# A change to a kernel

A Trainium2 kernel in raw Bass. Each change is traced through the code before it is run; then its result is given, and at the end why.

## The inputs

From the reference program:

~~~python
kernel_name = 'mk_flamingo_gated_d4_seqx_r8_9f570c'
~~~

The reference program's inputs, by name, type and shape:

~~~text
x: float32 [4, 512, 128]
ctx_1024: float32 [4, 154, 128]
mask_BxS2_bf1: bool [4, 154]
g_xattn: float32 [4]
g_ffn: float32 [4]
L0_xattn_Wq: float32 [128, 128]
L0_xattn_Wk: float32 [128, 128]
L0_xattn_Wv: float32 [128, 128]
L0_xattn_Wo: float32 [128, 128]
L0_xattn_q_norm_w: float32 [8]
L0_xattn_k_norm_w: float32 [8]
L0_ffn_gate_w: float32 [128, 8]
L0_ffn_gate_b: float32 [8]
L0_ffn_w1: float32 [8, 128, 512]
L0_ffn_b1: float32 [8, 512]
L0_ffn_w2: float32 [8, 512, 128]
L0_ffn_b2: float32 [8, 128]
L1_xattn_Wq: float32 [128, 1024]
L1_xattn_bq: float32 [1024]
L1_xattn_Wk: float32 [128, 1024]
L1_xattn_bk: float32 [1024]
L1_xattn_Wv: float32 [128, 1024]
L1_xattn_bv: float32 [1024]
L1_xattn_Wo: float32 [1024, 128]
L1_xattn_bo: float32 [128]
L1_xattn_ln_gamma: float32 [128]
L1_xattn_ln_beta: float32 [128]
L1_ffn_gate_w: float32 [128, 8]
L1_ffn_gate_up_w: float32 [8, 128, 512]
L1_ffn_down_w: float32 [8, 256, 128]
L2_xattn_Wq: float32 [128, 128]
L2_xattn_bq: float32 [128]
L2_xattn_Wk: float32 [128, 128]
L2_xattn_bk: float32 [128]
L2_xattn_Wv: float32 [128, 128]
L2_xattn_bv: float32 [128]
L2_xattn_Wo: float32 [128, 128]
L2_xattn_bo: float32 [128]
L2_ffn_w_ln1: float32 [128]
L2_ffn_Wq: float32 [128, 1024]
L2_ffn_Wkva: float32 [128, 48]
L2_ffn_Wkvb: float32 [16, 512]
L2_ffn_Wo: float32 [1024, 128]
L2_ffn_w_ln2: float32 [128]
L2_ffn_Wgate: float32 [128, 8]
L2_ffn_expert_bias: float32 [8]
L2_ffn_Wg: float32 [8, 128, 64]
L2_ffn_Wu: float32 [8, 128, 64]
L2_ffn_Wd: float32 [8, 64, 128]
L2_ffn_sWg: float32 [1, 128, 64]
L2_ffn_sWu: float32 [1, 128, 64]
L2_ffn_sWd: float32 [1, 64, 128]
L3_xattn_wq: float32 [8, 8]
L3_xattn_bq: float32 [8]
L3_xattn_wk: float32 [8, 8]
L3_xattn_bk: float32 [8]
L3_xattn_wv: float32 [8, 8]
L3_xattn_bv: float32 [8]
L3_xattn_wo: float32 [128, 128]
L3_xattn_bo: float32 [128]
L3_ffn_gate_w: float32 [16, 128]
L3_ffn_w_gate_up: float32 [16, 128, 128]
L3_ffn_w_down: float32 [16, 64, 128]
L3_ffn_shared_w_gate: float32 [352, 128]
L3_ffn_shared_w_up: float32 [352, 128]
L3_ffn_shared_w_down: float32 [128, 352]
L3_ffn_shared_gate_w: float32 [1, 128]
~~~

## The kernel

This version passes the check below. Parts that the changes do not touch are left out, as marked.

~~~python
from contextlib import ExitStack
import concourse.bass as bass
from concourse import mybir
import numpy as np
F32 = mybir.dt.float32
BF16 = mybir.dt.bfloat16
U8 = mybir.dt.uint8
ALU = mybir.AluOpType
ACT = mybir.ActivationFunctionType
X_AXIS = mybir.AxisListType.X
P = 128
D = 128
B = 4
SEQ = 512
# ... lines 15 to 18 left out
H = 16
# ... lines 20 to 23 left out
class Core:
    def __init__(self, nc, ctx):
# ... lines 26 to 39 left out
        self.quad = self.sb("quad", [P, 4])
# ... lines 41 to 48 left out
        self.psum = ctx.enter_context(nc.psum_tensor("psum", [P, 8, 512], F32))
# ... lines 50 to 53 left out
def setup(core, io, loads):
    nc = core.nc
    with ExitStack() as scope:
# ... lines 57 to 65 left out
        with nc.Block() as block:
# ... lines 67 to 75 left out
            def _(pool):
# ... lines 77 to 91 left out
                nc.gpsimd.memset(core.quad[:], 1.0).then_inc(groups, 1)
# ... lines 93 to 100 left out
                nc.gpsimd.affine_select(out=core.quad[:], in_=core.quad[:], compare_op=ALU.is_ge, fill=0.0, base=0,
                                        pattern=[[-32, 4]], channel_multiplier=1).then_inc(groups, 1)
                pool.wait_ge(groups, 6)
                nc.gpsimd.affine_select(out=core.quad[:], in_=core.quad[:], compare_op=ALU.is_ge, fill=0.0, base=31,
                                        pattern=[[32, 4]], channel_multiplier=-1).then_inc(groups, 1)
                pool.wait_ge(groups, 7)
                nc.gpsimd.tensor_copy(core.ot[:], core.quad[:].unsqueeze(2).to_broadcast([P, 4, 8]))
# ... lines 108 to 127 left out
            def _(dve):
# ... lines 129 to 139 left out
                nc.vector.tensor_copy(core.ctxt[:, :, :, 0:CTX - P], by_batch[:, :, P:CTX].unsqueeze(2).to_broadcast([P, B, 4, CTX - P]))
                nc.vector.tensor_scalar(core.ctxp[:, :, 0:CTX], by_batch, 1.0, None, ALU.mult)
class View:
    def __init__(self, ap):
        self.ap = ap
    def __getitem__(self, key):
        return self.ap[key] if key != slice(None) else self.ap
# ... lines 147 to 157 left out
def rows_rstd(core, name, dve_sem, act_sem, rms=False):
# ... lines 159 to 174 left out
def wide_attention(core, L, w, gate, loaded, n_loads, late_loads, slots_out, slots_gate, router):
    nc, psum = core.nc, core.psum
    DK, G = 64, 2
    NG = H // G
# ... lines 179 to 181 left out
    H0, H1, OV, OUT = 4, 5, 6, 7
    scale = float(DK) ** -0.5
    s = {n: nc.alloc_semaphore(f"{L}_{n}") for n in (
        "bq", "pad", "vec", "xn", "xt_ps", "xt", "q_ps", "q", "k_ps", "k", "v_ps", "v", "sc", "mx", "ex", "rs", "nm", "nt",
        "tr", "pt", "tt_ps", "tt", "pv", "o", "op", "yr", "yvar", "ysd", "bo_ps", "bo", "rvar", "rsd", "summed")}
    back = [nc.alloc_semaphore(f"{L}_back{b}") for b in range(B)]
    with ExitStack() as scope:
# ... lines 189 to 194 left out
        vm = sb("vm", [P, 2, H * DK])
        vt = sb("vt", [P, 2, H * DK])
        negmax = sb("negmax", [P, 2, 2, G, 2])
        total = sb("total", [P, 2, G, QT])
        praw = sb("praw", [P, 3, G, QT, CTX])
        pm = sb("pm", [P, 2, G, QT, MAIN])
        pt4 = sb("pt4", [P, 2, QT, 2 * G, 32])
        pT = sb("pT", [P, 3, G, SEQ])
        tT = sb("tT", [P, SEQ])
        oT = sb("oT", [P, 2, SEQ])
        bq = sb("bqs", [P, NG])
        bo = sb("bos", [1, D])
# ... lines 207 to 215 left out
        with nc.Block() as block:
# ... lines 217 to 222 left out
            def _(pool):
# ... lines 224 to 234 left out
                for n in range(NS):
# ... lines 236 to 243 left out
                    nc.gpsimd.tensor_tensor(pm[:, n % 2].rearrange("p j t k -> p (j t) k"),
                                            praw[:, n % 3, :, :, 0:MAIN].rearrange("p j t k -> p (j t) k"),
                                            inv.unsqueeze(2).to_broadcast([P, G * QT, MAIN]), ALU.mult).then_inc(s["nm"], 1)
                    if n >= 4:
                        pool.wait_ge(s["tt_ps"], n // 2 - 1)
                    i0 = G * (n % 2)
                    for j in range(G):
                        ins = nc.gpsimd.tensor_tensor(pt4[:, n // 2 % 2, :, i0 + j, 0:TAIL], praw[:, n % 3, j, :, MAIN:CTX],
                                                      total[:, n % 2, j, :].unsqueeze(2).to_broadcast([P, QT, TAIL]), ALU.mult)
                    ins.then_inc(s["nt"], 1)
            @block.tensor
            def _(pe):
# ... lines 256 to 264 left out
                def keys(b, i, bank):
                    g0, g1 = key_unit(i)
                    for g in range(g0, g1):
                        last = nc.tensor.matmul(psum[:, bank, (g - g0) * CTX:(g - g0 + 1) * CTX], w["wk"][:, g * P:(g + 1) * P],
                                                core.ctxT[:, b * CTX:(b + 1) * CTX], start=True, stop=True)
                    last.then_inc(s["k_ps"], 1)
                def value(b, i, bank):
                    rows = core.ctxT[:, b * CTX:b * CTX + MAIN] if i < 2 else core.ctxt[:, b].rearrange("p j k -> p (j k)")
                    nc.tensor.matmul(psum[:, bank, :], rows, w["wv"][:, (i % 2) * 512:(i % 2 + 1) * 512], start=True, stop=True).then_inc(s["v_ps"], 1)
                def scores(n, u):
                    b, g = n // NG, n % NG
                    if u == 0:
                        pe.wait_ge(s["q"], n + 1)
                        pe.wait_ge(s["k"], 3 * b + g // 3 + 1)
                    if n:
                        pe.wait_ge(s["ex"], G * QT * (n - 1) + QT * u + QT)
                    for x in range(2):
                        t = 2 * u + x
                        for j in range(G):
                            rows = slice(DK * j, DK * j + DK)
                            last = nc.tensor.matmul(psum[:, 2 * u + j, x * CTX:(x + 1) * CTX], qT[rows, g, t * P:(t + 1) * P], kT[rows, g, :],
                                                    start=True, stop=True)
                    last.then_inc(s["sc"], 1)
                def turned(m):
                    pe.wait_ge(s["nm"], m + 1)
                    if m:
                        pe.wait_ge(s["pt"], 2 * m)
                    for j in range(G):
                        for t in range(QT):
                            last = nc.tensor.transpose(psum[:, H0 + j, t * P:(t + 1) * P], pm[:, m % 2, j, t, :], core.ident[:])
                        last.then_inc(s["tr"], 1)
                def tails(m):
                    pe.wait_ge(s["nt"], m + 1)
                    pe.wait_ge(s["pt"], 2 * m + 2)
                    for t in range(QT):
                        last = nc.tensor.transpose(psum[:, H1, t * P:(t + 1) * P], pt4[:, m // 2 % 2, t].rearrange("p i k -> p (i k)"), core.ident[:])
                    last.then_inc(s["tt_ps"], 1)
                def values(m):
                    b, g = m // NG, m % NG
                    pe.wait_ge(s["pt"], 2 * m + 2)
                    pe.wait_ge(s["tt"], m // 2 + 1)
                    if g == 0:
                        pe.wait_ge(s["v"], 4 * (b + 1))
                    if m:
# ... lines 309 to 320 stand in the diff
                    if g == 0 and b:
                        pe.wait_ge(s["yr"], b)
                    for t in range(QT):
                        last = nc.tensor.matmul(psum[:, OUT, t * P:(t + 1) * P], oT[:, m % 2, t * P:(t + 1) * P], w["wo"][:, g * P:(g + 1) * P],
                                                start=(g == 0 and t == 0), stop=False, skip_group_check=True)
                    if g == NG - 1:
                        if b == 0:
                            pe.wait_ge(s["bo"], 1)
                        for t in range(QT):
                            last = nc.tensor.matmul(psum[:, OUT, t * P:(t + 1) * P], core.ones[0:1, :], bo[0:1, :],
                                                    start=False, stop=True, skip_group_check=True)
                    last.then_inc(s["op"], 1)
                pe.wait_ge(loaded, 16 * n_loads)
                for i in range(3):
# ... lines 335 to 352 stand in the diff
                        scores(n, 0)
                    if 0 <= n - 2 < NS:
                        m = n - 2
                        if n - 1 + NG < NS:
                            pe.wait_ge(s["q"], n + NG)
                        if g == 2:
                            pe.wait_ge(s["v"], min(4 * (b + 1), 4 * B))
                        if n < NS:
                            if g == 1 and b:
                                pe.wait_ge(s["v"], 4 * b + 3)
                            if g == 3 and b + 1 < B:
                                pe.wait_ge(s["k"], 3 * (b + 1) + 1)
                            if g == 5 and b + 1 < B:
                                pe.wait_ge(s["v"], 4 * (b + 1) + 1)
                            if g == 6 and b + 1 < B:
                                pe.wait_ge(s["k"], 3 * (b + 1) + 2)
                            if g == 7 and b + 1 < B:
                                pe.wait_ge(s["v"], 4 * (b + 1) + 2)
                            if g == 0:
                                pe.wait_ge(s["k"], 3 * (b + 1))
                        if m >= 2:
                            pe.wait_ge(s["tt"], m // 2)
                        if b == B - 1 and g == 3:
                            pe.wait_ge(router.s["xt"], 1)
                        if b == B - 1 and g == 5:
                            pe.wait_ge(router.s["lg"], 1)
                        turned(m)
                    if n < NS:
                        scores(n, 1)
                    if 0 <= n - 4 < NS:
                        values(n - 4)
                    if n < NS:
                        if b + 1 < B:
                            if n >= 2:
                                pe.wait_ge(s["pt"], 2 * (n - 2) + 1)
                            if n == 1:
                                pe.wait_ge(s["q"], NG + 1)
                            if g == 0:
                                rowsT(b + 1, H0)
                            query(n + NG, H0)
                        elif g in (2, 4):
                            pe.wait_ge(s["pt"], 2 * (n - 2) + 1)
                            if g == 2:
                                router.rowsT(pe, 0, xn[:, 1], H0)
                            else:
                                router.logits(pe, 0, router.xnT, H0)
                    if n >= 3 and n % 2 and n - 2 < NS:
                        tails(n - 2)
                    if n < NS:
                        if n >= 2:
# ... lines 403 to 412 stand in the diff
                    if 0 <= n - 5 < NS:
                        output(n - 5)
            @block.scalar
            def _(act):
                act.wait_ge(loaded, 16 * n_loads)
                nc.scalar.activation(bq[:], w["bq"][:], ACT.Copy, scale=scale).then_inc(s["bq"], 1)
                def rows_root(b):
                    act.wait_ge(s["rvar"], b + 1)
                    own = core.std[:, b * QT:(b + 1) * QT]
                    nc.scalar.activation(own, own, ACT.Sqrt).then_inc(s["rsd"], 1)
                def rowsT(b, bank):
                    act.wait_ge(s["xt_ps"], b + 1)
                    if b:
                        act.wait_ge(s["q_ps"], b * NG)
                    nc.scalar.activation(xnT[:], psum[:, bank, :], ACT.Copy).then_inc(s["xt"], 1)
                def query(m, bank):
                    act.wait_ge(s["q_ps"], m + 1)
                    nc.scalar.activation(qT[:, m % NG, :], psum[:, bank, :], ACT.Identity, scale=scale, bias=bq[:, m % NG:m % NG + 1]).then_inc(s["q"], 1)
                def keys(b, i, bank):
                    g0, g1 = key_unit(i)
                    act.wait_ge(s["k_ps"], 3 * b + i + 1)
                    for g in range(g0, g1):
                        ins = nc.scalar.activation(kT[:, g, :], psum[:, bank, (g - g0) * CTX:(g - g0 + 1) * CTX], ACT.Identity, bias=w["bk"][:, g:g + 1])
                    ins.then_inc(s["k"], 1)
                def exps(n, u):
                    act.wait_ge(s["mx"], 2 * n + u + 1)
                    if u == 0:
                        if n >= 3:
                            act.wait_ge(s["nt"], n - 2)
                        if n >= 2:
                            act.wait_ge(s["nt"], n - 1)
                    for j in range(G):
                        for x in range(2):
                            t = 2 * u + x
                            nc.scalar.activation(praw[:, n % 3, j, t, :], psum[:, 2 * u + j, x * CTX:(x + 1) * CTX], ACT.Exp,
                                                 bias=negmax[:, n % 2, u, j, x:x + 1], accum_out=total[:, n % 2, j, t:t + 1]).then_inc(s["ex"], 1)
                def values(m):
                    act.wait_ge(s["pv"], m + 1)
                    if m >= 2:
                        act.wait_ge(s["op"], m - 1)
                    nc.scalar.activation(oT[:, m % 2, :], psum[:, OV, :], ACT.Copy).then_inc(s["o"], 1)
                def root(b):
                    act.wait_ge(s["yvar"], b + 1)
                    nc.scalar.activation(sdv[:], sdv[:], ACT.Sqrt).then_inc(s["ysd"], 1)
# ... lines 457 to 460 left out
                rowsT(0, OUT)
# ... lines 462 to 470 left out
                        values(n - 4)
                    if n < NS and b + 1 < B:
                        if g == 0:
                            rowsT(b + 1, H0)
                        query(n + NG, H0)
                        if g in (2, 5, 7):
                            keys(b + 1, (2, 5, 7).index(g), H1)
                    if b == B - 1 and g == 2:
                        router.rows_out(act, 0, router.xnT[:], H0)
                    if n == 6:
                        rows_root(2)
                    if g == 6 and b:
                        if b == 1:
                            rows_root(3)
                        root(b - 1)
                        if b == B - 2:
                            router.spread_root(act)
                root(B - 1)
            @block.vector
            def _(dve):
                v = Steps(dve, s["vec"], 0, 0)
                def summed(b):
                    dve.wait_ge(back[b], 16 * 2 * QT)
                    pairs = results[b].rearrange("p (k d) -> p k d", d=D)
                    wt = core.slot_wt[:, b * QT:(b + 1) * QT, :].rearrange("p t r -> p (t r)")
                    v.step(nc.vector.tensor_tensor(pairs, pairs, wt.unsqueeze(2).to_broadcast([P, 2 * QT, D]), ALU.mult))
                    v.done()
                    halves = results[b].rearrange("p (t r d) -> p t r d", r=2, d=D)
                    nc.vector.tensor_tensor(y[:], halves[:, :, 0, :], halves[:, :, 1, :], ALU.add).then_inc(s["summed"], 1)
                    dve.wait_ge(s["summed"], b + 1)
                    update_rows(core, v, b, y[:].rearrange("p t d -> p (t d)"), slots_gate, y, parts, mv)
                    nc.vector.tensor_scalar(core.std[:, b * QT:(b + 1) * QT], core.stat[:, b * QT:(b + 1) * QT, 1], LN_EPS, None, ALU.add).then_inc(s["rvar"], 1)
                def normed(b):
                    dve.wait_ge(s["rsd"], b + 1)
                    v.step(nc.vector.reciprocal(core.rstd[:, b * QT:(b + 1) * QT], core.std[:, b * QT:(b + 1) * QT]))
                    v.done()
                    if b >= 3:
                        dve.wait_ge(s["yr"], b - 2)
                    for t in range(QT):
                        n = b * QT + t
                        ins = nc.vector.tensor_scalar(xn[:, b % 3, t, :], core.resid[:, n, :], core.stat[:, n, 0:1], core.rstd[:, n:n + 1],
                                                      ALU.subtract, ALU.mult)
                    ins.then_inc(s["xn"], 1)
                def value(b, i, bank):
# ... lines 515 to 521 stand in the diff
                    dve.wait_ge(s["sc"], 2 * n + u + 1)
                    nc.vector.tensor_reduce(negmax[:, n % 2, u].rearrange("p j x -> p (j x)").rearrange("p (j x) -> p j x", x=2),
                                            psum[:, 2 * u:2 * u + 2, 0:2 * CTX].rearrange("p j (x k) -> p j x k", x=2),
                                            X_AXIS, ALU.max, negate=True).then_inc(s["mx"], 1)
                def inverted(n):
                    dve.wait_ge(s["ex"], G * QT * (n + 1))
                    nc.vector.reciprocal(total[:, n % 2].rearrange("p j t -> p (j t)"), total[:, n % 2].rearrange("p j t -> p (j t)")).then_inc(s["rs"], 1)
                def turned(m):
                    if m >= 3:
                        dve.wait_ge(s["pv"], m - 2)
                    for j in range(G):
                        dve.wait_ge(s["tr"], 2 * m + j + 1)
                        nc.vector.tensor_copy(pT[:, m % 3, j, :], psum[:, H0 + j, :]).then_inc(s["pt"], 1)
                def tails(m):
                    dve.wait_ge(s["tt_ps"], m // 2 + 1)
                    nc.vector.tensor_copy(tT[:], psum[:, H1, :]).then_inc(s["tt"], 1)
                def finished(b, part):
                    if part == 0:
                        dve.wait_ge(s["op"], NG * (b + 1))
                        nc.vector.tensor_tensor(y[:], psum[:, OUT, :].rearrange("p (t d) -> p t d", d=D), xn[:, b % 3], ALU.add).then_inc(s["yr"], 1)
                        dve.wait_ge(s["yr"], b + 1)
                        for t in range(QT):
                            v.step(nc.vector.bn_stats(parts[:, t, :], y[:, t, :]))
                        v.done()
                        for t in range(QT):
                            v.step(nc.vector.bn_aggr(mv[:, t, :], parts[:, t, :]))
                        v.done()
                        nc.vector.tensor_scalar(sdv[:], mv[:, :, 1], LN_EPS, None, ALU.add).then_inc(s["yvar"], 1)
                    if part == 1:
                        dve.wait_ge(s["ysd"], b + 1)
                        v.step(nc.vector.reciprocal(sdv[:], sdv[:]))
                        v.done()
                        for t in range(QT):
                            v.step(nc.vector.tensor_scalar(y[:, t, :], y[:, t, :], mv[:, t, 0:1], sdv[:, t:t + 1], ALU.subtract, ALU.mult))
                        v.done()
                        v.step(nc.vector.tensor_tensor(y[:], y[:], w["gamma"][:].unsqueeze(1).to_broadcast([P, QT, D]), ALU.mult))
                        v.done()
                        v.step(nc.vector.tensor_tensor(y[:], y[:], w["beta"][:].unsqueeze(1).to_broadcast([P, QT, D]), ALU.add))
                        v.done()
                    if part == 2:
                        add_rows(core, v, b, y[:].rearrange("p t d -> p (t d)"), gate, y)
# ... lines 563 to 574 stand in the diff
                        maxima(n, 0)
                    if 0 <= n - 1 < NS:
                        inverted(n - 1)
                    if 0 <= n - 2 < NS:
                        turned(n - 2)
                    if n < NS:
                        maxima(n, 1)
# ... lines 582 to 590 stand in the diff
                        if b == B - 2:
                            router.spread(dve, v)
                    if n == 2:
                        summed(2)
                    if n == 7:
                        normed(2)
                    if n == 11:
                        summed(3)
                    if n == 15:
                        normed(3)
                    if b and g == 7 and b < B:
                        finished(b - 1, 1)
                    if b >= 2 and g == 0:
                        finished(b - 2, 2)
                    if b == B - 1 and g == 1:
                        dve.wait_ge(s["xt_ps"], 2)
                        router.front_first(dve, v, xn[:, 1])
                    if b == B - 1 and g in (4, 5):
                        router.best(dve, v, 0, g - 4, H0)
                finished(B - 1, 0)
                finished(B - 1, 1)
                finished(B - 1, 2)
def add_rows(core, v, b, src, gate, new, base=None):
    rb = core.resid[:, bass.ds(b * QT, QT), :].rearrange("p t d -> p (t d)") if base is None else base
    v.step(core.nc.vector.scalar_tensor_tensor(out=new[:].rearrange("p t d -> p (t d)"), in0=src,
                                               scalar=1.0 if gate is None else core.gate[:, gate:gate + 1],
                                               in1=rb, op0=ALU.mult, op1=ALU.add))
    v.done()
def keep_rows(core, v, b, new, parts, mv, dest=None):
    nc = core.nc
    rb = (dest or core.resid)[:, bass.ds(b * QT, QT), :].rearrange("p t d -> p (t d)")
    for t in range(QT):
        v.step(nc.vector.bn_stats(parts[:, t, :], new[:, t, :]))
    v.done()
    v.step(nc.vector.tensor_scalar(rb, new[:].rearrange("p t d -> p (t d)"), 1.0, None, ALU.mult))
    for t in range(QT):
        v.step(nc.vector.bn_aggr(mv[:, t, :], parts[:, t, :]))
    v.done()
    v.step(nc.vector.tensor_scalar(core.stat[:, bass.ds(b * QT, QT), :], mv[:], 1.0, None, ALU.mult))
    v.done()
def update_rows(core, v, b, src, gate, new, parts, mv):
    add_rows(core, v, b, src, gate, new)
    keep_rows(core, v, b, new, parts, mv)
NK = 5
# ... lines 635 to 638 left out
def narrow_attention(core, L, w, gate, kind, loaded, n_loads, late_loads=(), router=None, dispatch=None):
    nc, psum = core.nc, core.psum
    rope, masked, plain = kind == "rope", kind == "mask", kind == "plain"
    DK, NG, QB = 8, 4, 3
# ... lines 643 to 645 left out
    LANES, OUT, SUMS = 2, 6, 7
    scale = 128.0 ** -0.5 if plain else float(DK) ** -0.5
    s = {n: nc.alloc_semaphore(f"{L}_{n}") for n in (
        "prep", "k_zero", "q_ones", "vz_zero", "bvb", "made", "stats", "sd", "vec", "xn", "xt_ps", "xt", "q_ps", "rms_s", "rms_v",
        "q_raw", "k_raw", "v_ps", "vz", "vt", "q_f", "k_f", "qt_ps", "kt_ps", "qc", "kc", "pen_ps", "pen",
        "bias_ps", "bias", "biased", "sc", "mx", "mt_ps", "mrow", "s2", "pt", "pv", "ov", "on", "out", "added")}
# ... lines 652 to 655 left out
    with ExitStack() as scope:
# ... lines 657 to 665 left out
        vt = sb("vt", [P, B, NG, NG, DK])
        negmax = sb("negmax", [P, 2, 2, NG, 2 * QT])
        mrow = sb("mrow", [2 * NG, 2, SEQ])
        pT = sb("pT", [P, 2 * NG, SEQ])
# ... lines 670 to 714 left out
        with nc.Block() as block:
            @block.sync
            def _(sp):
# ... lines 718 to 721 left out
                def queries_in(f):
# ... lines 723 to 729 left out
                    if f >= QB:
                        sp.dma_start(q4[9:128:32, f % QB, :, :], core.ones[0:1, 0:64].unsqueeze(1).to_broadcast([1, 128, 64])).then_inc(q_in[f], 16)
# ... lines 732 to 742 left out
                sp.dma_start(k4[9:128:32, :, :, :], core.ones[0:1, 0:80].unsqueeze(1).to_broadcast([1, 128, 80])).then_inc(pen_in, 16)
# ... lines 744 to 768 left out
            def _(pool):
                pool.wait_ge(loaded, 16 * n_loads)
                if plain:
                    hm = core.hmask[:].rearrange("p (c j) -> p c j", c=NG).unsqueeze(3).to_broadcast([P, NG, NG, DK])
                    for dst, src in ((wkp[:].rearrange("p j d c -> p c j d"), w["wk"]), (wqp[:].rearrange("p j d c -> p c j d"), w["wq"]),
                                     (wvb[:].rearrange("p (c j) d -> p c j d", c=NG), w["wv"])):
                        nc.gpsimd.tensor_tensor(dst, src[:].unsqueeze(1).unsqueeze(1).to_broadcast([P, NG, NG, DK]), hm, ALU.mult).then_inc(s["prep"], 1)
# ... lines 776 to 785 left out
                if not rope:
                    pool.wait_ge(s["bias"], 2)
                    for b in range(B):
                        pool.wait_ge(s["xn"], b + 1)
                        rows = core.resid[:, b * QT:(b + 1) * QT, :]
                        nc.gpsimd.tensor_tensor(rows, rows, gbo[:].unsqueeze(1).to_broadcast([P, QT, D]), ALU.add).then_inc(s["biased"], 1)
            @block.tensor
            def _(pe):
# ... lines 794 to 821 left out
                def keysT(f, bank):
                    pe.wait_ge(s["k_f"], (2 if masked else 4) * (f + 1))
                    pe.wait_ge(s["vt"], f + 1)
# ... lines 825 to 832 left out
                def first_scores(m):
# ... lines 834 to 838 left out
                    if m == 1:
                        pe.wait_ge(s["vt"], B)
# ... lines 841 to 847 left out
                    for k in range(count):
                        c, t = 2 * half + (off + k) // QT, (off + k) % QT
                        for j in range(NG):
                            rows = slice(32 * j, 32 * j + 32)
# ... lines 852 to 856 left out
                def scores(f, i0, i1):
                    if f >= B:
                        return
                    for i in range(i0, i1):
# ... lines 861 to 877 left out
                        for k in range(count):
                            c, t = 2 * half + (off + k) // QT, (off + k) % QT
                            for j in (2 * h, 2 * h + 1):
                                rows = slice(32 * j, 32 * j + 32)
# ... lines 882 to 884 left out
                def max_rows(p):
                    pe.wait_ge(s["mx"], UNITS // 2 * (p + 1))
                    cols = negmax[:, p // 2 % 2, p % 2].rearrange("p j e -> p (j e)").rearrange("p (x t) -> p t x", t=QT)
                    for t in range(QT):
                        last = nc.tensor.transpose(psum[0:2 * NG, 0, t * P:(t + 1) * P], cols[:, t, :], core.ident[:])
                    last.then_inc(s["mt_ps"], 1)
                def scoresT(b, c):
# ... lines 892 to 896 left out
                    for x in (range(c, c + 1) if c < NG else range(NG)):
                        for j in range(NG):
                            rows = slice(32 * j, 32 * j + 32)
# ... lines 900 to 908 left out
                def products(b, c):
# ... lines 910 to 913 left out
                    if c == 0:
                        pe.wait_ge(s["vz"], b + 1)
                        pe.wait_ge(s["vt"], b + 1)
# ... lines 917 to 920 left out
                    for j in range(NG):
                        x = c * P + 32 * j
                        nc.tensor.matmul(psum[32 * j:32 * j + 32, OUT, :], vz[:, b, x:x + 32] if c < NG else vt[:, b, j].rearrange("p c d -> p (c d)"),
                                         pT[:, (n % 2) * NG + j, :], start=(c == 0), stop=(c == NG))
                def sums(b, c):
# ... lines 926 to 930 left out
                    for j in range(NG):
                        last = nc.tensor.matmul(psum[32 * j:32 * j + 32, SUMS, :], core.oz[:, c, :] if c < NG else core.ot[:].rearrange("p c d -> p (c d)"),
                                                pT[:, (n % 2) * NG + j, :], start=(c == 0), stop=(c == NG))
                    last.then_inc(s["pv"], 1)
                def output(b):
# ... lines 936 to 942 left out
                    for t in range(QT):
                        pe.wait_ge(s["on"], 2 * b + t // 2 + 1)
                        last = nc.tensor.matmul(psum[:, 1, t * P:(t + 1) * P], oT[:, t * P:(t + 1) * P], w["wo"][:], start=True, stop=True)
# ... lines 946 to 973 left out
                if not rope:
                    pe.wait_ge(s["mx"], UNITS)
                    pe.wait_ge(s["bvb"], 1)
                    nc.tensor.matmul(psum[:, OUT, 0:D], bvb[:], w["wo"][:], start=True, stop=True).then_inc(s["bias_ps"], 1)
# ... lines 978 to 1044 left out
            def _(act):
                def filled(x):
                    nc.scalar.activation(q4[:, x].rearrange("p c q -> p (c q)"), core.oneb[:, 0:1].to_broadcast([P, NG * SEQ]), ACT.Copy).then_inc(s["q_ones"], 1)
# ... lines 1048 to 1085 left out
                def exps(b, c):
                    n = SLOTS * b + c
                    if n >= 2:
                        act.wait_ge(s["pv"], n - 1)
                    for j in range(NG):
                        act.wait_ge(s["s2"], NG * n + j + 1)
                        nc.scalar.activation(pT[:, (n % 2) * NG + j, :], psum[:, LANES + j, :], ACT.Exp, scale=scale).then_inc(s["pt"], 1)
                def values(b):
                    if b < 0:
                        return
                    act.wait_ge(s["pv"], SLOTS * (b + 1))
                    if b:
                        act.wait_ge(s["on"], 2 * b)
                    nc.scalar.activation(ov[:], psum[:, OUT, :], ACT.Copy).then_inc(s["ov"], 1)
# ... lines 1100 to 1103 left out
                nc.scalar.activation(vz[:].rearrange("p f e -> p (f e)"), core.oneb[:, 0:1].to_broadcast([P, B * NG * WIDE]), ACT.Copy,
# ... lines 1105 to 1168 left out
            def _(dve):
# ... lines 1170 to 1180 left out
                def contexts(f):
# ... lines 1182 to 1185 left out
                    elif masked:
                        if f:
                            dve.wait_ge(s["k_f"], 2 * f)
                        v.step(nc.vector.tensor_tensor(kraw[:], bank[0:KH, 0:2 * D].rearrange("p (x e) -> p x e", x=2),
                                                       w["bk"][0:KH, :].unsqueeze(1).to_broadcast([KH, 2, D]), ALU.add))
                        v.done()
                        for x in range(2):
                            nc.vector.tensor_tensor(kf[:, f, x].rearrange("p h d -> p (h d)").rearrange("p (j d c) -> p c j d", j=NG, c=NG),
                                                    kraw[:, x].rearrange("p (c j d) -> p c j d", j=NG, c=NG),
                                                    m_f[:, f, x:x + 1].unsqueeze(2).unsqueeze(3).to_broadcast([KH, NG, NG, DK]), ALU.mult).then_inc(s["k_f"], 1)
# ... lines 1196 to 1201 left out
                    nc.vector.tensor_tensor(vt[:, f], bank[:, 384:512].rearrange("p (c j d) -> p j c d", c=NG, j=NG),
                                            core.quad[:].unsqueeze(1).unsqueeze(3).to_broadcast([P, NG, NG, DK]), ALU.mult).then_inc(s["vt"], 1)
# ... lines 1204 to 1226 left out
                def rotated(x, rows, nt, root, cs, sn, wn, done):
# ... lines 1228 to 1232 left out
                    v.step(nc.vector.tensor_tensor(tmp, x, root.unsqueeze(2).to_broadcast(full), ALU.mult))
                    v.done()
                    v.step(nc.vector.tensor_tensor(x, tmp, wn[0:rows, :].unsqueeze(1).to_broadcast(full), ALU.mult))
# ... lines 1236 to 1238 left out
                    bv = tmpb.rearrange("p (t h) d -> p t h d", h=H)
                    shape = [rows, nt, H, DK // 2]
                    cb = cs[0:rows, :, :].unsqueeze(2).to_broadcast(shape)
                    sbn = sn[0:rows, :, :].unsqueeze(2).to_broadcast(shape)
                    lo, hi = slice(0, DK // 2), slice(DK // 2, DK)
                    v.step(nc.vector.tensor_tensor(av[:, :, :, lo], xv[:, :, :, lo], cb, ALU.mult))
                    v.step(nc.vector.tensor_tensor(av[:, :, :, hi], xv[:, :, :, hi], cb, ALU.mult))
                    v.step(nc.vector.tensor_tensor(bv[:, :, :, lo], xv[:, :, :, hi], sbn, ALU.mult))
                    v.step(nc.vector.tensor_tensor(bv[:, :, :, hi], xv[:, :, :, lo], sbn, ALU.mult))
                    v.done()
                    xg = x.rearrange("p (t h) d -> p t (h d)", h=H).rearrange("p t (j d c) -> p t c j d", j=NG, c=NG)
                    ag, bg = (y.rearrange("p t (c j) d -> p t c j d", c=NG) for y in (av, bv))
# ... lines 1251 to 1278 left out
                def normalised(b):
# ... lines 1280 to 1286 left out
                    for x in range(2):
                        cols = slice(x * 256, (x + 1) * 256)
                        nc.vector.tensor_tensor(oT[:, cols], ov[:, cols], rsum[:, cols], ALU.mult).then_inc(s["on"], 1)
# ... lines 1290 to 1309 left out
                if masked:
# ... lines 1311 to 1314 left out
                    v.step(nc.vector.tensor_tensor(pen[:], pen[:], w["pad"][:].unsqueeze(1).to_broadcast([KH, B, 2]), ALU.add))
                    v.done()
                    nc.vector.tensor_copy(pen_w[:], pen[:].rearrange("p b c -> p c b").unsqueeze(2).to_broadcast([KH, 2, H, B])).then_inc(s["made"], 1)
# ... lines 1318 to 1331 left out
                if not rope:
                    dve.wait_ge(s["bias_ps"], 1)
                    nc.vector.tensor_tensor(gbo[:], psum[:, OUT, 0:D], w["bo"][:], ALU.add).then_inc(s["bias"], 1)
# ... lines 1335 to 1377 left out
class Router:
    def __init__(self, core, scope, L, w, E, loaded, n_loads, extra=None, x1=None):
        self.core, self.nc, self.w, self.E = core, core.nc, w, E
# ... lines 1381 to 1404 left out
        core, s = self.core, self.s
# ... lines 1406 to 1423 left out
        nc, core, at0 = self.nc, self.core, 0 if rstd is self.rstd0 else f * QT
# ... lines 1425 to 1448 left out
    def best(self, dve, v, f, r, bank):
        nc, s, E, NL = self.nc, self.s, self.E, self.NL
        le = self.lg[:, :, 0:E]
        revb = self.rev[:].unsqueeze(1).to_broadcast([P, QT, E])
        def across(x):
            return x.unsqueeze(2).to_broadcast([P, QT, E])
        if r == 0:
# ... lines 1456 to 1458 left out
            if "gate_b" in self.w:
                nc.vector.tensor_tensor(self.lg[:], src, self.w["gate_b"][:].unsqueeze(1).to_broadcast([P, QT, E]), ALU.add).then_inc(s["lg"], 1)
# ... lines 1461 to 1484 left out
def experts(router, L, w, gate, items, loaded, n_loads):
    core, E, extra, x1 = router.core, router.E, router.extra, router.x1
    nc, psum = core.nc, core.psum
# ... lines 1488 to 1506 left out
    with ExitStack() as scope:
# ... lines 1508 to 1521 left out
        with nc.Block() as block:
# ... lines 1523 to 1595 left out
            def _(dve):
# ... lines 1597 to 1601 left out
                def across(x):
                    return x.unsqueeze(2).to_broadcast([P, QT, E])
# ... lines 1604 to 1661 left out
class Dispatch:
    GROUPS = ((0, 8), (8, 12), (12, 16))
    def __init__(self, core, scope, L, w, loaded, n_loads, capacity, slots_in, zeroed):
        self.core, self.nc, self.w = core, core.nc, w
# ... lines 1666 to 1678 left out
        self.before = sb("before", [P, 3, E], BF16)
# ... lines 1680 to 1685 left out
        self.rows = sb("rows", [P, QT, D])
# ... lines 1687 to 1707 left out
        core = self.core
# ... lines 1709 to 1731 left out
    def logits_in(self, dve, k, lg, bank):
# ... lines 1733 to 1735 left out
        self.nc.vector.tensor_tensor(lg, self.core.psum[:, bank, 0:n * E].rearrange("p (t e) -> p t e", e=E),
                                     self.w["gate_b"][:].unsqueeze(1).to_broadcast([P, n, E]), ALU.add).then_inc(self.s["lg"], 1)
    def best(self, dve, v, k, lg, tmp):
# ... lines 1739 to 1743 left out
        revb = self.rev[:].unsqueeze(1).to_broadcast([P, n, E])
        def across(x):
            return x.unsqueeze(2).to_broadcast([P, n, E])
# ... lines 1747 to 1786 left out
    def place(self, dve, v, k, tmp, bank):
# ... lines 1788 to 1795 left out
        v.step(nc.vector.tensor_tensor(slot, ranks, self.first[:].unsqueeze(1).to_broadcast([P, n, E]), ALU.add))
# ... lines 1797 to 1831 left out
def sparse_experts(dispatch, L, w, loaded, n_loads, b2, slots_out):
    core, capacity, slots_in = dispatch.core, dispatch.capacity, dispatch.slots_in
    nc, psum = core.nc, core.psum
# ... lines 1835 to 1845 left out
    with ExitStack() as scope:
# ... lines 1847 to 1858 left out
        with nc.Block() as block:
# ... lines 1860 to 1932 left out
            def _(dve):
# ... lines 1934 to 1950 left out
                for e in range(E + 1):
# ... lines 1952 to 1956 left out
                    if e:
# ... lines 1958 to 1961 left out
                        nc.vector.tensor_tensor(ys[:, e - 1, 0:m0, :], bank[:, 0:m0, :],
                                                b2b[:, e - 1, :].unsqueeze(1).to_broadcast([P, m0, D]), ALU.add)
                        nc.vector.tensor_tensor(ys[0:nt, e - 1, mt, :], bank[0:nt, mt, :], b2b[0:nt, e - 1, :], ALU.add).then_inc(s["y"], 1)
def causal_attention(core, L, w, x1, loaded, n_loads, router):
    nc, psum = core.nc, core.psum
    DK, NOPE, ROPE, R = 64, 32, 32, 16
    KEY = ROPE + R
    NG, NQUAD, HB = 8, 4, 4
# ... lines 1970 to 1981 left out
    s = {n: nc.alloc_semaphore(f"{L}_{n}") for n in (
        "var", "sd", "vec", "gvec", "rv", "rms", "const", "wqn", "wt_ps", "wt", "wa_ps", "wp", "wo_ps", "wvo", "xr", "fp", "fr", "krot",
        "qd", "qp", "sc", "mx", "ex", "rs", "nm", "tr", "pt", "pv", "o", "out", "yr")}
# ... lines 1985 to 1990 left out
    with ExitStack() as scope:
# ... lines 1992 to 2009 left out
        pT = sb("pT", [P, 2, 10, HB, P])
# ... lines 2011 to 2019 left out
        def turn_queries(on, v, tmp, t):
            x = qpad[:, t, :, 0:ROPE]
            x0, x1_ = x[:, :, 0::2], x[:, :, 1::2]
            cos = w["cos"][:, t, :].unsqueeze(1).to_broadcast([P, H, ROPE // 2])
            sin = w["sin"][:, t, :].unsqueeze(1).to_broadcast([P, H, ROPE // 2])
# ... lines 2025 to 2045 left out
        with nc.Block() as block:
            @block.gpsimd
            def _(pool):
# ... lines 2049 to 2062 left out
                for n in range(N):
# ... lines 2064 to 2067 left out
                    if u == 4:
                        x = mine.rearrange("p (a k) -> p a k", a=4)
                        ins = nc.gpsimd.tensor_tensor(x, x, inv.unsqueeze(2).to_broadcast([P, 4, 2 * P]), ALU.mult)
                    elif u % 2 == 0:
                        x = mine.rearrange("p (a k) -> p a k", a=2)
                        ins = nc.gpsimd.tensor_tensor(x, x, inv[:, 0:2].unsqueeze(2).to_broadcast([P, 2, SEQ]), ALU.mult)
                    else:
                        x = mine.rearrange("p (a k) -> p a k", a=2)
                        nc.gpsimd.tensor_tensor(x[:, :, 0:3 * P], x[:, :, 0:3 * P], inv[:, 0:2].unsqueeze(2).to_broadcast([P, 2, 3 * P]), ALU.mult)
                        ins = nc.gpsimd.tensor_tensor(x[:, :, 3 * P:], x[:, :, 3 * P:], inv[:, 2:4].unsqueeze(2).to_broadcast([P, 2, P]), ALU.mult)
# ... lines 2078 to 2080 left out
                    if f < B and f:
                        if x == 1:
                            pool.wait_ge(s["fr"], count(k) + 1)
                            pool.wait_ge(s["qp"], QT * (f - 1) + 1)
                            if f >= 2:
                                pool.wait_ge(s["pv"], NQUAD * (f - 1))
# ... lines 2087 to 2093 left out
            def _(pe):
# ... lines 2095 to 2130 left out
                def scores(i):
# ... lines 2132 to 2137 left out
                    if u == 4:
                        for a in range(2):
                            for j in range(2):
                                rows = slice(DK * j, DK * j + DK)
                                nc.tensor.matmul(psum[:, bank + j, 2 * P * a:2 * P * a + 2 * P], qT[rows, 2 * c + a, P:2 * P], kT[rows, b % 2, 0:2 * P],
                                                 start=(a == 0), stop=True, skip_group_check=True)
                        for j in range(2):
                            diag = psum[:, bank + j, :].rearrange("p (a k) -> p a k", a=2)[:, :, P:2 * P]
                            last = nc.tensor.matmul(diag, core.identb[:], future[:], start=False, stop=True, skip_group_check=True)
                    elif u % 2 == 0:
                        g = 2 * c + u // 2
                        for j in range(2):
                            rows = slice(DK * j, DK * j + DK)
                            nc.tensor.matmul(psum[:, bank + j, :], qT[rows, g, 3 * P:SEQ], kT[rows, b % 2, :], start=True, stop=True)
                        for j in range(2):
                            last = nc.tensor.matmul(psum[:, bank + j, 3 * P:SEQ], core.identb[:], future[:, 0, :], start=False, stop=True,
                                                    skip_group_check=True)
                    else:
                        g = 2 * c + u // 2
                        for j in range(2):
                            rows = slice(DK * j, DK * j + DK)
                            nc.tensor.matmul(psum[:, bank + j, 0:3 * P], qT[rows, g, 2 * P:3 * P], kT[rows, b % 2, 0:3 * P], start=True, stop=True)
                        for j in range(2):
                            rows = slice(DK * j, DK * j + DK)
                            nc.tensor.matmul(psum[:, bank + j, 3 * P:SEQ], qT[rows, g, 0:P], kT[rows, b % 2, 0:P], start=False, stop=True,
                                             skip_group_check=True)
                        for j in range(2):
                            last = nc.tensor.matmul(psum[:, bank + j, 2 * P:SEQ], core.identb[:], future[:].rearrange("p a k -> p (a k)"),
                                                    start=False, stop=True, skip_group_check=True)
# ... lines 2167 to 2176 left out
                def values(q):
# ... lines 2178 to 2183 left out
                    for k in range(QT):
                        at0 = SPOT[k] + k if k < 3 else SPOT[3]
                        for j in range(HB):
                            last = nc.tensor.matmul(psum[32 * j:32 * j + 32, VAL, k * P:SEQ], kpad[:, b % 2, k, 0, ROPE:DK],
                                                    pT[:, q % 2, at0:at0 + QT - k, j, :], start=(k == 0), stop=(k == QT - 1), skip_group_check=True)
                    last.then_inc(s["pv"], 1)
                def output(b):
                    pe.wait_ge(s["o"], NQUAD * (b + 1))
                    for c in range(NQUAD):
                        for t in range(QT):
                            last = nc.tensor.matmul(psum[:, VAL, t * P:(t + 1) * P], oT[:, c, t * P:(t + 1) * P], wvo[:, c, :],
                                                    start=(c == 0 and t == 0), stop=(c == NQUAD - 1), skip_group_check=True)
# ... lines 2196 to 2205 left out
                for c in range(NQUAD):
                    for j in range(HB):
                        rows = slice(32 * j, 32 * j + 32)
                        last = nc.tensor.matmul(psum[:, 2 + j, c * R:(c + 1) * R], wqnT[rows, c, :], wkT[rows, c, 0:R], start=True, stop=True)
                last.then_inc(s["wa_ps"], 1)
                for c in range(NQUAD):
                    for j in range(HB):
                        rows = slice(32 * j, 32 * j + 32)
                        last = nc.tensor.matmul(psum[rows, 6, c * P:(c + 1) * P], wkT[rows, c, :], w["wo"][rows, c, :], start=True, stop=True)
# ... lines 2215 to 2238 left out
            def _(act):
# ... lines 2240 to 2298 left out
                def values(q):
                    act.wait_ge(s["pv"], q + 1)
# ... lines 2301 to 2318 left out
            def _(dve):
# ... lines 2320 to 2357 left out
                def turned(m):
# ... lines 2359 to 2361 left out
                    if q >= 2 and u == 0:
                        dve.wait_ge(s["pv"], q - 1)
                    src = psum[:, TURN:TURN + 2, :]
                    if u == 4:
                        for j in range(2):
                            ins = nc.vector.tensor_copy(pT[:, q % 2, 1:5:3, j::2, :],
                                                        src[:, j, :].rearrange("p (a k x) -> p k a x", a=2, k=2))
                    else:
                        t = 3 if u % 2 == 0 else 2
                        heads = slice(u // 2 * 2, u // 2 * 2 + 2)
                        nc.vector.tensor_copy(pT[:, q % 2, t:t + 7:3, heads, :],
                                              src[:, :, 0:3 * P].rearrange("p j (k x) -> p k j x", x=P))
                        ins = nc.vector.tensor_copy(pT[:, q % 2, 7 if t == 3 else 0, heads, :], src[:, :, 3 * P:SEQ])
# ... lines 2375 to 2428 left out
def build(nc, io):
    with ExitStack() as ctx:
        core = Core(nc, ctx)
# ... lines 2432 to 2457 left out
        regrouped(L, w, sem, "wo", D, io["L0_xattn_Wo"])
# ... lines 2459 to 2474 left out
        core.arena = core.sb("expert_arena", [P, 2 * 8 * 512])
        core.arena_used = 0
# ... lines 2477 to 2485 left out
        loads.append((slots_in[0:CAPACITY * 8, :].rearrange("(t p) d -> p t d", p=P), core.zero[:].unsqueeze(1).to_broadcast([P, CAPACITY * 8 // P, D]),
# ... lines 2487 to 2491 left out
        core.projections = core.sb("projections", [P, 4, H * 64])
# ... lines 2493 to 2495 left out
        w["wo"] = View(core.projections[:, 3, :].rearrange("p (c d) -> p c d", d=D))
        load(L, w, sem, "wo", [P, 8, D], io["L1_xattn_Wo"].rearrange("(c p) d -> p c d", p=P))
        w["wo"] = w["wo"][:].rearrange("p c d -> p (c d)")
        for n in ("q", "k"):
            load(L, w, sem, "b" + n, [P, 8], io[f"L1_xattn_b{n}"])
        load(L, w, sem, "bv", [P, 8], io["L1_xattn_bv"].rearrange("(g p) -> p g", p=P))
        load(L, w, sem, "bo", [1, D], row(io["L1_xattn_bo"]))
# ... lines 2503 to 2512 left out
        core.spare = w["gu"], w["dn"]
        items = [([(w["gu"][:, e, c * P:(c + 1) * P], w["gu"][:, e, 256 + c * P:256 + (c + 1) * P], P) for c in range(2)],
                  [(e, [(c, slice(0, P), w["dn"][:, e, c, :]) for c in range(2)])]) for e in range(8)]
# ... lines 2516 to 2522 left out
        regrouped(L, w, sem, "wo", D, io["L2_xattn_Wo"])
# ... lines 2524 to 2526 left out
        load(L, w, sem, "bo", [P, D], io["L2_xattn_bo"].partition_broadcast(P))
# ... lines 2528 to 2540 left out
        load(L, w, sem, "wo", [P, 4, D], io["L2_ffn_Wo"])
# ... lines 2542 to 2556 left out
        lo, hi = slice(0, 64), slice(64, 128)
# ... lines 2558 to 2570 left out
        regrouped(L, w, sem, "wo", D, io["L3_xattn_wo"])
# ... lines 2572 to 2574 left out
        load(L, w, sem, "bo", [P, D], io["L3_xattn_bo"].partition_broadcast(P))
# ... lines 2576 to 2593 left out
        items.append(([(w["swg"][:, k * P:k * P + m], w["swu"][:, k * P:k * P + m], m) for k, m in enumerate(widths)],
                      [(16, [(k, slice(0, m), w["swd"][0:m, k, :]) for k, m in enumerate(widths)])]))
# ... lines 2596 to 2598 left out
        setup(core, io, [x for x in loads if x[3] == 0])
# ... lines 2600 to 2607 left out
def kernel(**inputs):
# ... lines 2609 to 2622 left out
    for n in ("Wq", "Wk", "Wv", "Wo", "bv", "bo", "ln_gamma", "ln_beta"):
# ... lines 2624 to 2630 left out
    for n in ("bq", "bk", "bv", "bo"):
# ... lines 2632 to 2643 left out
    for n in ("bq", "bk", "bv"):
# ... lines 2645 to 2668 left out
~~~

## The check

Each version is built for the chip and then run in the instruction-level simulator with its race detector on. The run must end, and the outputs must be finite and agree with the reference within bounds. A version can fail by a data race, a semaphore race, a deadlock, NaN or inf, wrong values, a read of memory that it has not written, or a refusal by the build. The simulator fills memory that was never written with NaN and refuses most reads of bytes that still belong to an earlier tile. The race detector takes semaphore waits and drains, with what follows from them, as order. Queue order serves between TensorE's matmuls and transposes, except in the row-tile case below; on another engine it does not order a compute instruction's write after an earlier compute instruction's read, whatever the distance. It also counts as data races, when nothing orders them, two engines on one PSUM bank and 32-partition quadrant, reads included; two matmuls from different row tiles of one tiling mode into one bank and quadrant; and two Pool instructions in which different Q7 cores both read or both write the same 16 partitions, the cores being counted from each operand's start partition. A wait on an engine's compute instruction covers its earlier compute instructions. Most reads of SBUF or PSUM bytes last written under another tensor's name are refused, padding included.

## Change 1, to the kernel above

~~~diff
--- before.py
+++ after.py
@@ -309,12 +309,8 @@
                         pe.wait_ge(s["o"], m)
                     for j in range(G):
                         h = G * g + j
-                        nc.tensor.matmul(psum[DK * j:DK * j + DK, OV, :], vm[:, b % 2, h * DK:(h + 1) * DK], pT[:, m % 3, j, :], start=True, stop=False)
-                    for j in range(G):
-                        h = G * g + j
-                        rows = slice(32 * (h % 4), 32 * (h % 4) + 32)
-                        last = nc.tensor.matmul(psum[DK * j:DK * j + DK, OV, :], vt[rows, b % 2, h * DK:(h + 1) * DK], tT[rows, :], start=False, stop=True)
-                    last.then_inc(s["pv"], 1)
+                        nc.tensor.matmul(psum[DK * j:DK * j + DK, OV, :], vm[:, b % 2, h * DK:(h + 1) * DK], pT[:, m % 3, j, :], start=True, stop=True)
+                    nc.tensor.matmul(psum[:, OV, :], vt[:, b % 2, g * P:(g + 1) * P], tT[:], start=False, stop=True, skip_group_check=True).then_inc(s["pv"], 1)
                 def output(m):
                     b, g = m // NG, m % NG
                     pe.wait_ge(s["o"], m + 1)
@@ -335,18 +331,24 @@
                     keys(0, i, i)
                 for i in range(4):
                     value(0, i, 3 + i)
+                for g in range(NG):
+                    last = nc.tensor.matmul(psum[0:1, OUT, 0:D], w["bv"][:, g:g + 1], w["wo"][:, g * P:(g + 1) * P], start=(g == 0), stop=(g == NG - 1))
+                last.then_inc(s["bo_ps"], 1)
+                for i in range(4):
+                    if i < 3:
+                        pe.wait_ge(s["k"], i + 1)
+                    else:
+                        pe.wait_ge(s["v"], 1)
+                    value(1, i, i)
+                pe.wait_ge(s["bo"], 1)
                 rowsT(0, OUT)
                 for g in range(NG):
-                    if g < 3:
-                        pe.wait_ge(s["k"], g + 1)
+                    if g < 4:
+                        pe.wait_ge(s["v"], 5 + g)
                     elif g < 7:
                         pe.wait_ge(s["v"], g - 2)
                     query(g, g)
                 pe.wait_ge(s["q"], NG)
-                for g in range(NG):
-                    last = nc.tensor.matmul(psum[0:1, OUT, 0:D], w["bv"][:, g:g + 1], w["wo"][:, g * P:(g + 1) * P], start=(g == 0), stop=(g == NG - 1))
-                last.then_inc(s["bo_ps"], 1)
-                pe.wait_ge(s["bo"], 1)
                 for n in range(NS + 5):
                     b, g = n // NG, n % NG
                     if n < NS:
@@ -403,10 +405,10 @@
                             pe.wait_ge(s["pt"], 2 * (n - 2) + 2)
                         if n >= 3 and n % 2:
                             pe.wait_ge(s["tt"], (n - 1) // 2)
-                        if b and g in (0, 1):
+                        if b >= 2 and g in (0, 1):
                             value(b, 2 + g, H1)
                         if b + 1 < B:
-                            if g in (4, 6):
+                            if b and g in (4, 6):
                                 value(b + 1, g // 2 - 2, H1)
                             if g in (2, 5, 7):
                                 keys(b + 1, (2, 5, 7).index(g), H1)
@@ -515,7 +517,13 @@
                     dve.wait_ge(s["v_ps"], 4 * b + i + 1)
                     if b >= 2 and i == 0:
                         dve.wait_ge(s["pv"], NG * (b - 1))
-                    nc.vector.tensor_copy((vm if i < 2 else vt)[:, b % 2, (i % 2) * 512:(i % 2 + 1) * 512], psum[:, bank, :]).then_inc(s["v"], 1)
+                    cols = slice((i % 2) * 512, (i % 2 + 1) * 512)
+                    if i < 2:
+                        nc.vector.tensor_copy(vm[:, b % 2, cols], psum[:, bank, :]).then_inc(s["v"], 1)
+                    else:
+                        nc.vector.tensor_tensor(vt[:, b % 2, cols].rearrange("p (x c e) -> p x c e", x=2, c=4),
+                                                psum[:, bank, :].rearrange("p (x c e) -> p x c e", x=2, c=4),
+                                                core.quad[:].unsqueeze(1).unsqueeze(3).to_broadcast([P, 2, 4, DK]), ALU.mult).then_inc(s["v"], 1)
                 def maxima(n, u):
                     if n >= 2 and u == 0:
                         dve.wait_ge(s["ex"], G * QT * (n - 1))
@@ -563,12 +571,14 @@
                         keep_rows(core, v, b, y, parts, mv)
                 for i in range(4):
                     value(0, i, 3 + i)
+                dve.wait_ge(s["bo_ps"], 1)
+                nc.vector.tensor_tensor(bo[:], psum[0:1, OUT, 0:D], w["bo"][:], ALU.add).then_inc(s["bo"], 1)
+                for i in range(4):
+                    value(1, i, i)
                 summed(0)
                 normed(0)
                 summed(1)
                 normed(1)
-                dve.wait_ge(s["bo_ps"], 1)
-                nc.vector.tensor_tensor(bo[:], psum[0:1, OUT, 0:D], w["bo"][:], ALU.add).then_inc(s["bo"], 1)
                 for n in range(NS + 5):
                     b, g = n // NG, n % NG
                     if n < NS:
@@ -582,9 +592,9 @@
                     if n >= 3 and n % 2 and n - 2 < NS:
                         tails(n - 2)
                     if n < NS:
-                        if b and g in (0, 1):
+                        if b >= 2 and g in (0, 1):
                             value(b, 2 + g, H1)
-                        if b + 1 < B and g in (4, 6):
+                        if b and b + 1 < B and g in (4, 6):
                             value(b + 1, g // 2 - 2, H1)
                     if b and g == 5:
                         finished(b - 1, 0)
~~~

### Trace

1. The diff, hunk by hunk.
 - PE `values(m)`: the two main matmuls now end with `stop=True`. The two 32-row tail matmuls become one 128-row, 128-column matmul of `vt[:, b % 2, g*P:(g+1)*P]` with `tT[:]` into bank OV=6, carrying the `pv` increment.
 - PE prologue: the bias matmuls (bank 7, `bo_ps`) move up to follow `value(0, ..)`. `value(1, i, i)` is issued into banks 0 to 3. The `bo` wait precedes `rowsT(0, OUT)`. The query waits change.
 - PE loop: `value` calls are dropped for b=0 at g=4,6 and for b=1 at g=0,1.
 - DVE `value`: i=2,3 multiply by `core.quad` instead of copying.
 - DVE prologue: the bias add and `value(1, ..)` move before `summed(0)`.
 - DVE loop: the same `value` calls are dropped.

2. Does the masked full-height product give the same sum? For i=2,3 the 512 columns split as x=2, c=4, e=64, so head h = 8*(i%2)+4x+c, and c = h%4. `quad` keeps 1.0 where p-32c >= 0 and 31-p+32c >= 0, hence on p//32 == c. Column block h of `vt` is therefore nonzero only on rows 32*(h%4)..+31, the rows the old slice took. On the moving side, `pt4[..., i0 + j, ..]` with i0 = G*(n%2) puts head h at slot h%4, and the transpose of `"p i k -> p (i k)"` puts it at rows 32*(h%4). For g=3, heads 6 and 7 use rows 64-95 and 96-127, and output partitions 0-63 and 64-127 are their columns. The sums match.

3. Can the extra rows of `tT` be NaN or stale, since 0*NaN is NaN? All four slots belong to the same pair: at m=4, slots 0-3 hold heads 8..11. `values(m)` waits `tt >= m//2+1`, and `tails` runs for odd m after `nt >= m+1`, so both groups are in. DVE copies the whole `[P, SEQ]`. The initial contents of padding columns in `pt4`, if TAIL is under 32, are set on left-out lines. Every one of those rows was already multiplied by the former 32-row slices for some head of the pair.

4. Could DVE overwrite `tT` while the wider matmul reads it? `tails(m)` waits `tt_ps >= m//2+1`. At n=5 PE issues `values(1)` before `tails(3)`, and the increment on the later PE transpose covers the earlier matmul, because matmuls complete in program order. Pair 0 is finished by then. Closed.

5. PSUM flags in OV. j=0 with start=True clears and sets quadrants 0-1; j=1 does so for quadrants 2-3, on all 512 columns. The Trainium skill page on PSUM says a matmul without `first_mm` adds where the bit is set, so the 128-partition matmul adds everywhere. `stop` has no effect on the chip per that page, and `skip_group_check=True` is given for the continued group. Each matmul contracts over all 128 rows, so no two differ in row tile. The next write of OV waits `o >= m`.

6. `quad` as an operand: it is written in `setup` by Pool, under its own name in `core`, in an earlier block that ends before this one. DVE in `narrow_attention` reads the same tile in the same 4-D broadcast form. The new operation has one PSUM input and one SBUF input starting at partition 0, with an SBUF output: legal for VectorE. `[P,4]` becomes `[P,2,4,64]`, equal to both other operands.

7. Prologue banks on PE. Keys use 0,1,2; `value(0)` uses 3,4,5,6; the bias uses 7. `value(1,0,0)` waits `k>=1`, the next ones `k>=2` and `k>=3`, each set by ACT's last read of that bank. `value(1,3,3)` waits `v>=1`, set by DVE's read of bank 3. Then `rowsT(0, OUT)` follows `bo>=1`, which DVE sets when it has read bank 7. `query(g,g)`: g=0..3 wait `v>=5..8`, exactly `value(1,g)` leaving bank g; g=4,5,6 wait `v>=2,3,4`, exactly `value(0,1..3)`. g=7 takes bank 7 after rowsT; the order against ACT's read of it rests on query's left-out body, which the moved bias no longer touches.

8. Does the new order close a cycle? PE issues the bias with no wait on DVE. DVE does `value(0)`, the bias add, then `value(1)` needing `v_ps` 5..8. PE issues these after `k` 1..3 and `v` 1. So ACT must run `keys(0, ..)` without first needing `summed(0)`. The four ACT lines before `rowsT(0, OUT)` are left out; a root placed before the keys would wait on `rvar`, now behind `value(1)`. Nothing printed shows that placement. After that, `summed(0)`, `normed(0)` lead to `rowsT` on PE as formerly.

9. Bias operands moved earlier: `w["bv"]` and `w["wo"]` are read after `pe.wait_ge(loaded, 16 * n_loads)`. DVE's `w["bo"]` follows `bo_ps`, hence that same wait. PE's reads of `bo[0:1]` sit behind `bo>=1` in both places. No count changes: `bo` is incremented once.

10. Loop counts. `v` reaches 8 before n=0, in the order 4b+i+1. At b=1, g=4 and 6 give `value(2,0)` and `value(2,1)`, 9 and 10; at b=2, g=0,1 give 11 and 12; `value(3, ..)` gives 13..16. PE and DVE carry identical conditions. PE waits: b=0 g=5 wants 5, g=7 wants 6, b=1 g=1 wants 7, g=2 wants 8, all already met; b=1 g=5 wants 9, issued at g=4; b=2 g=2 wants 12. Last batch g=2 wants 16, issued at b=3 g=1. The H1 waits that became trivial guarded writes that are gone; keys at g=2,5,7 retain the `k` waits at g=3,6,0.

11. Buffer reuse of `vm`/`vt`: `value(1)` fills half 1, untouched before. `value(2,0)` on half 0 waits `pv>=8`, which `values(7)` sets at n=11, before n=12 on PE. The single full matmul carries `pv`, so the wait covers its read of `vt` too. `value(3,0)` waits `pv>=16`.

12. Weighing: no race, count error or layout error was found. The riskiest new access is `value(1, i, i)` into banks shared with keys and queries, closed by `pe.wait_ge(s["k"], i + 1)` and `pe.wait_ge(s["v"], 5 + g)`. The remaining doubt is the unprinted ACT order before `rowsT(0, OUT)`. The forecast is a pass.

Verdict before the run: it passes the check (chance of passing: 88 in 100).

### Result

The version passed the check. It also gave the right result on a Trainium2 chip.

## Why change 1 passed

A near version failed with a data race:

~~~text
PsumBankConflict: PSUM bank conflict (core 0): Activation READ(psum) and the earlier PE WRITE(psum) both use PSUM bank 1, partitions 0-31, and nothing orders them: the earlier instruction is PE instruction #964 and engine Activation is only synchronized with PE instructions through #954.
Prior Instruction I-3256 :  PE Matmult out=[dt.float32@psum_set+666:[[4096, 128], [1, 154]]] in=[dt.float32@L1x_kT_set+78848:[[1232, 64], [1, 154]], dt.float32@L1x_qT_set+262272:[[4096, 64], [1, 128]]] start_tensor_calc=True stop_tensor_calc=True tile_size=(64, 128) tile_position=(64, 0)  update:S[L1x_sc]++1
[cut]
~~~

From that version to this one:

~~~diff
--- before.py
+++ after.py
@@ -310,5 +310,5 @@
                     for j in range(G):
                         h = G * g + j
-                        nc.tensor.matmul(psum[DK * j:DK * j + DK, OV, :], vm[:, b % 2, h * DK:(h + 1) * DK], pT[:, m % 3, j, :], start=True, stop=False)
+                        nc.tensor.matmul(psum[DK * j:DK * j + DK, OV, :], vm[:, b % 2, h * DK:(h + 1) * DK], pT[:, m % 3, j, :], start=True, stop=True)
                     nc.tensor.matmul(psum[:, OV, :], vt[:, b % 2, g * P:(g + 1) * P], tT[:], start=False, stop=True, skip_group_check=True).then_inc(s["pv"], 1)
                 def output(m):
@@ -349,4 +349,5 @@
                         pe.wait_ge(s["v"], g - 2)
                     query(g, g)
+                pe.wait_ge(s["q"], NG)
                 for n in range(NS + 5):
                     b, g = n // NG, n % NG
~~~

The rule, from the check and the Trainium skill's PSUM page: two engines must not use one PSUM bank and quadrant without an order.

The easiest place to break is the end of the reordered prologue. `query(g, g)` fills banks 0 to 7, and ACT evacuates each bank, raising `s["q"]` by one. Then `scores(0, 0)` writes banks 0 and 1, and `scores(0, 1)` writes banks 2 and 3. The `pe.wait_ge(s["q"], n + 1)` under `if u == 0:` wants only 1 at n=0, which covers bank 0 alone, and `if n:` skips the `ex` wait. So `pe.wait_ge(s["q"], NG)`, wanting 8, is what keeps ACT's reads of banks 1 to 3 ahead of these writes. The passing kernel had it before the bias matmuls; here it stays though those matmuls moved away.

The near version lacked it. The message names a matmul at `psum_set+666`, which is 512 + 154: bank 1, x=1, j=1. `qT_set+262272` is partition 64 times 4096, plus 128: g=0, t=1. It carries `L1x_sc`, so it is likely the last matmul of `scores(0, 0)`. The read is likely `query(1, 1)`; the message does not name it. The other differing line, `stop=True`, orders nothing.

The masked tail product holds because `quad` zeroes `vt` outside rows 32*(h%4) to +31.

The trace in hindsight. The deciding work was steps 2, 5, 7 and 10: the mask, the accumulation bits, the bank handover to `value(1, ..)` and to the queries, and the `v` counts. The trace did not follow the next handover, from queries in banks 0 to 3 to `scores(0, ..)`, which is where the near version raced; `pe.wait_ge(s["q"], NG)` is not examined, and step 12 named another access as riskiest.

Steps 3, 7 and 8 rested partly on left-out lines: the padding of `pt4`, the body of `query` and the ACT order before `rowsT(0, OUT)`. The pass settles all three for this version.

To carry over. When prologue work is reordered around PSUM banks, follow each bank to its first user in the main loop, and check that a wait counts every earlier reader of that bank, not only the first one.
